# A change to a kernel

A Trainium2 kernel in raw Bass. Each change is traced through the code before it is run; then its result is given, and at the end why.

## The inputs

From the reference program:

~~~python
kernel_name = 'mk_adaln_attn_ffn_d2_seqx_r8_0fa919'
~~~

The reference program's inputs, by name, type and shape:

~~~text
x: float32 [16, 128, 128]
cond_8: float32 [16, 8]
L0_cond_skill_gate: float32 [8, 128, 512]
L0_cond_skill_up: float32 [8, 128, 512]
L0_cond_skill_down: float32 [8, 512, 128]
L0_cond_shared_gate: float32 [128, 512]
L0_cond_shared_up: float32 [128, 512]
L0_cond_shared_down: float32 [512, 128]
L0_attn_key_in: float32 [256, 4, 128]
L0_attn_value_in: float32 [256, 4, 128]
L0_attn_ln_g: float32 [128]
L0_attn_ln_b: float32 [128]
L0_attn_Wu: float32 [256, 128]
L0_attn_bu: float32 [256]
L0_attn_Wv: float32 [256, 128]
L0_attn_bv: float32 [256]
L0_attn_Wb: float32 [128, 128]
L0_attn_bb: float32 [128]
L0_attn_qqw: float32 [128]
L0_attn_qqb: float32 [128]
L0_attn_qkw: float32 [128]
L0_attn_qkb: float32 [128]
L0_attn_lqw: float32 [128]
L0_attn_lqb: float32 [128]
L0_attn_lkw: float32 [128]
L0_attn_lkb: float32 [128]
L0_attn_Wo: float32 [128, 256]
L0_attn_bo: float32 [128]
L0_attn_w_rel: float32 [127]
L0_cond2_W_base: float32 [128, 128]
L0_cond2_b_base: float32 [128]
L0_cond2_As: float32 [8, 16, 128]
L0_cond2_Bs: float32 [8, 128, 16]
L0_ffn_w_gate: float32 [384, 128]
L0_ffn_w_up: float32 [384, 128]
L0_ffn_w_down: float32 [128, 384]
L1_cond_weight: float32 [8, 128, 128]
L1_cond_mask: float32 [128, 128]
L1_cond_bias: float32 [128]
L1_attn_weight_q: float32 [128, 128]
L1_attn_weight_k: float32 [128, 128]
L1_attn_weight_v: float32 [128, 128]
L1_attn_theta: float32 [128]
L1_cond2_W_up: float32 [8, 256, 128]
L1_cond2_b_up: float32 [8, 256]
L1_cond2_W_gate: float32 [8, 256, 128]
L1_cond2_b_gate: float32 [8, 256]
L1_cond2_W_down: float32 [8, 128, 256]
L1_cond2_b_down: float32 [8, 128]
L1_ffn_sim_matrix: float32 [128, 16]
L1_ffn_gates: float32 [16]
L1_ffn_q_proj: float32 [16, 128, 128]
L1_ffn_k_proj: float32 [16, 128, 128]
L1_ffn_v_proj: float32 [16, 128, 128]
L1_ffn_o_proj: float32 [16, 128, 128]
~~~

## The kernel

This version passes the check below. Parts that the changes do not touch are left out, as marked.

~~~python
from contextlib import ExitStack
import numpy as np
import concourse.bass as bass
from concourse import mybir
F32 = mybir.dt.float32
F16 = mybir.dt.float16
BF16 = mybir.dt.bfloat16
I32 = mybir.dt.int32
I16 = mybir.dt.int16
U16 = mybir.dt.uint16
ALU = mybir.AluOpType
ACT = mybir.ActivationFunctionType
X_AX = mybir.AxisListType.X
NB, S, D = 16, 128, 128
# ... lines 15 to 23 left out
QMAX = 32767.0
# ... lines 25 to 28 left out
CI = {n: i for i, n in enumerate(COLS)}
PK0 = {"WuT": (0, 256), "WvT": (256, 512), "WbT": (512, 640), "WbsT": (640, 768), "WoT": (768, 1024),
       "As": (1024, 1152), "BsT": (1152, 1280), "WbaseT": (1280, 1408), "relb": (1408, 1536)}
PK1 = {"ident": (0, 128), "decT": (128, 256), "amask": (256, 384), "cos": (384, 400), "sin": (400, 416),
       "condR": (416, 432), "sim": (432, 448), "iota16": (448, 704), "kmask": (704, 720)}
PK1N = 720
PKA = {"iota8": (0, 128), "gates": (128, 144)}
PK2 = {"WqT": (0, 128), "WkT": (128, 256), "Wv1": (256, 384)}
PASSES = ((0, 0), (0, 1), (1, 0))
SPLIT = ((0, 0), (1, 0), (0, 1))
LANES = [
    (("up", 48), ("basemm", 4), ("u0mm", 4), ("u1mm", 4), ("vmm", 8), ("kmm", 4), ("gmm", 8), ("womm", 4), ("loramm", 4),
     ("ffmm", 24), ("ffdown", 12), ("x3mm", 4), ("mlp_up", 16), ("prod_q", 60)),
    (("down", 48), ("weffmm", 4), ("fwt", 3), ("ret_amm", 1), ("wbotmm", 8), ("zmm", 4), ("mlp_down", 16), ("prod_o", 64)),
# ... lines 43 to 49 stand in the diff
    (("route_exp", 2), ("theta", 1), ("q_sh", 4), ("sq", 4), ("rt_exp", 2), ("ptt", 4)),
    (("x_hi", 4), ("wt16", 1), ("wts", 3), ("ot_hi", 4)),
    (("gated", 48), ("weff", 4), ("diag", 4), ("fw_lo", 3), ("sin", 32), ("k", 4), ("g", 8), ("x1", 4), ("l_max", 4), ("l_lo", 4),
# ... lines 53 to 59 stand in the diff
    (("chosen", 5), ("l1p", 1), ("relm", 1), ("cos", 32), ("p16", 8)),
    (("rope", 10), ("p16_hi", 8)),
]
PLACE = {}
for lane in LANES:
    at = 0
    for signal, count in lane:
        PLACE[signal] = (lane[0][0], at)
        at += count
def home(name):
    return PLACE.get(name, (name, 0))
class Eng:
    def __init__(self, e, by_home):
        self.e, self.by_home, self.met = e, by_home, {}
    def wait_ge(self, name, value):
        of, begin = home(name)
        if self.met.get(of, 0) < begin + value:
            self.met[of] = begin + value
            self.e.wait_ge(self.by_home(of), begin + value)
# ... lines 79 to 81 left out
    def next(self):
        self.n += 1
        return self.sems(self.name)
def program(nc, A, out):
    with ExitStack() as ctx:
        def sb(name, shape, dt=F32):
            return ctx.enter_context(nc.sbuf_tensor(name, shape, dt))
        table, newest, raised = {}, {}, {}
        def S(name):
            of, begin = home(name)
            assert begin >= newest.get(of, 0), name
            newest[of] = begin
            raised[name] = raised.get(name, 0) + 1
            return by_home(of)
# ... lines 96 to 99 left out
        BK = [ctx.enter_context(nc.psum_tensor(f"bk{i}", [128, 512], F32)) for i in range(8)]
        RA = sb("RA", [128, 13824])
        RB = sb("RB", [128, 8192])
        RC = sb("RC", [128, 6144])
        STG = sb("STG", [128, 2, 1536])
        XT = sb("XT", [128, N])
        X16 = sb("X16", [128, 2, N], F16)
        QT = sb("QT", [128, N])
        WK = sb("WK", [128, 2, 2048])
        PK0T = sb("PK0T", [128, 1536])
        PK1T = sb("PK1T", [128, PK1N])
        PKAT = sb("PKAT", [128, 144])
        PK2T = sb("PK2T", [128, 384])
        COL = sb("COL", [128, len(COLS)])
        C2B = sb("C2B", [128, 5, 8])
        BV = sb("BV", [3, 256])
        ON3 = sb("ON3", [3, 128], BF16)
        BV3 = sb("BV3", [3, 4, 256], BF16)
        WEFF = sb("WEFF", [128, N])
        WBOT = sb("WBOT", [128, N])
        FW = RB[:, 6656:7808].rearrange("p (k n) -> p k n", k=9)
        FW16 = sb("FW16", [128, 2, 9, 128], F16)
        AW16 = sb("AW16", [128, 2, 640], F16)
        XH = WBOT[:, :].bitcast(F16).rearrange("p (h n) -> p h n", h=2)
        CONDB = sb("CONDB", [128, 16, 8])
        SM = sb("SM", [128, 40, 16])
        SL = RB[:, 1536:3072].rearrange("p (k n) -> p k n", k=12)
        ROPE = sb("ROPE", [128, 8, 16])
        ONESK = sb("ONESK", [128, 128])
        ONES = sb("ONES", [128, 128])
        ATT = sb("ATT", [128, 3, 128])
        WCOL = sb("WCOL", [128, 2, 16])
# ... lines 132 to 138 stand in the diff
        def pk1(n):
            return PK1T[:, PK1[n][0]:PK1[n][1]]
        def pka(n):
            return PKAT[:, PKA[n][0]:PKA[n][1]]
        def pk2(n):
            return PK2T[:, PK2[n][0]:PK2[n][1]]
        def col(n):
            return COL[:, CI[n]:CI[n] + 1]
        def cc(c):
            return slice(512 * c, 512 * c + 512)
        def bb_(b):
            return slice(128 * b, 128 * b + 128)
        def big(j):
# ... lines 152 to 158 left out
        SHW = STG[:, 0, :]
        W16 = STG[:, 1, :].bitcast(F16)
        slots = [RA[:, 1536 * i:1536 * i + 1536] for i in range(9)] + [RC[:, 3072 + 1536 * i:4608 + 1536 * i] for i in range(2)]
        GU16 = RC[:, 0:3072].bitcast(F16).rearrange("p (r h n) -> p r h n", r=3, h=2)
        L1W = RB[:, 4608:5632]
        L1M = RB[:, 5632:6656]
        BSC = WBOT[:, :]
        KRF = RB[:, 7808:8064]
        KR = KRF.rearrange("p (b j) -> p b j", b=16)
        FB = QS[:, 16:52]
# ... lines 169 to 186 left out
        UNITS = len(real)
# ... lines 188 to 193 left out
        def pair_free(k):
            kind, a, _ = order[k]
            return {"mean": ("cent", a + 1), "var": ("var", a + 1)}.get(kind) or ("gated", idx[k] + 1)
        ROUTED, EXP_IN, WEIGHTS, BIASES = 13, 15, 24, 29
        PREP = {"bsc": 1, "kr": 2, "aw": 3, "fb": 6, "fq1": 7, "fq2": 9, "fq": 10, "th": 11, "sn": 12, "on3": 18, "bv": 21}
        ROUTER, EXP_RT = 35, 17
        Q_AT, Q_STEPS = (0, 1, 2, 3, 0), (2, 4, 6, 9, 12)
# ... lines 201 to 207 left out
        XF = X16[:, :, :].rearrange("p a n -> p (a n)").bitcast(F32)
        QK = XF
# ... lines 210 to 216 left out
        LT = XF
        MX = QS
# ... lines 219 to 234 left out
        C2W += [STG[:, i // 2, CE * (i % 2):CE * (i % 2) + CE] for i in range(4)] + [RC[:, CE * i:CE * i + CE] for i in range(8)]
# ... lines 236 to 241 left out
        iota16 = pk1("iota16").rearrange("p (t e) -> p t e", e=16)
        WTS = RA[0:16, 12288:13824]
        WR = [WEFF[:, 512 * i:512 * i + 512] for i in range(4)] + [QT[:, 512 * i:512 * i + 512] for i in range(4)]
        WR += [STG[:, i // 3, 512 * (i % 3):512 * (i % 3) + 512] for i in range(6)] + [PK0T[:, 512 * i:512 * i + 512] for i in range(3)]
# ... lines 246 to 274 left out
        def tensor(e):
# ... lines 276 to 298 left out
            def down(k):
# ... lines 300 to 318 left out
                t.then_inc(S("down"), 1)
# ... lines 320 to 323 left out
            def var(c, bank):
# ... lines 325 to 327 left out
                if c == 2:
                    q.wait_ge("prep", PREP["sn"])
                    t = e.matmul(bank[:, 16:32], ONES[:, :], sm(20), start=True, stop=True)
                t.then_inc(S("varmm"), 1)
            for k in range(NU + 3):
# ... lines 333 to 339 left out
                if k - 3 in idx:
                    down(k - 3)
            q.wait_ge("gated", UNITS)
            def weff(c):
                q.wait_ge("prep", PREP["bsc"])
# ... lines 345 to 352 left out
            for c in range(4):
# ... lines 354 to 357 left out
                e.matmul(BK[2 + c % 2][:, :], ONES[:, :], BSW[:, cc(c)], start=True, stop=True).then_inc(S("rstd"), 1)
            for w, _, dst, name in PROJ:
                for c in range(4):
                    bk = 4 + c
                    q.wait_ge("xn", c + 1)
                    q.wait_ge("prep", PREP["aw"])
# ... lines 364 to 373 left out
                if name == "base":
                    for i in range(3):
                        q.wait_ge("prep", PREP["fq"])
                        q.wait_ge(*(("cent", 4), ("var", 4), ("xg", 3))[i])
                        for kk in range(3):
                            t = e.transpose(BK[i][:, 128 * kk:128 * kk + 128], FW[:, 3 * i + kk, :], pk1("ident"))
                        t.then_inc(S("fwt"), 1)
                    q.wait_ge("prep", PREP["th"])
                    q.wait_ge("base", 3)
                    e.matmul(BK[6][:, 0:128], pk2("WqT"), ATT[:, 1, :], start=True, stop=True).then_inc(S("ret_amm"), 1)
            q.wait_ge("prep", PREP["bv"])
            for t2 in range(8):
                bk = t2 % 4
                q.wait_ge(*(("fw_lo", bk + 1) if t2 < 3 else ("xg", 4) if t2 == 3 else ("v", t2 - 3)))
                for h in range(2):
                    o = BK[bk][:, 256 * h:256 * h + 256]
                    for n, (wp, xp) in enumerate(SPLIT):
                        e.matmul(o, xnv[xp][:, 2 * t2 + h, :], AW16[:, wp, 256:512], start=(n == 0), stop=False)
                    t = e.matmul(o, ON3[:, :], BV3[:, 3, :], start=False, stop=True)
                t.then_inc(S("vmm"), 1)
            for c in range(4):
                q.wait_ge("sin", 32)
                q.wait_ge(*(("v", 5 + c) if c < 2 else ("kadd", c - 1)))
# ... lines 397 to 403 stand in the diff
                    q.wait_ge("v", 8)
                    if c < 2:
                        q.wait_ge("u1", 2)
                    else:
                        q.wait_ge("g", 2 * (c - 2) + ch + 1)
# ... lines 409 to 414 stand in the diff
                for ch in range(2):
                    t = e.matmul(BK[6 + c % 2][:, :], pk0("WoT")[:, 128 * ch:128 * ch + 128], U[ch][:, cc(c)], start=(ch == 0), stop=(ch == 1))
# ... lines 417 to 451 stand in the diff
                    t = e.matmul(BK[p % 7][:, :], FW16[:, wp, 3 * wi + j, :], LH[xp][:, cc(c)], start=(n == 0), stop=(n == 2))
# ... lines 453 to 459 stand in the diff
                    q.wait_ge("fw_lo", 3)
                    if j == 0:
                        q.wait_ge("ff", 24)
                    for n, (wp, xp) in enumerate(PASSES):
                        t = e.matmul(BK[c][:, :], FW16[:, wp, 6 + j, :], OH[j][xp][:, cc(c)], start=(j == 0 and n == 0), stop=(j == 2 and n == 2))
                    t.then_inc(S("ffdown"), 1)
            def x3mm(c):
                q.wait_ge("x2", c + 1)
                q.wait_ge("wbot", 8)
                q.wait_ge(*(("ff", 24) if c < 2 else ("x3", c - 1)))
                for i in range(4):
                    t = e.matmul(BK[4 + c % 2][:, bb_(i)], WBOT[:, bb_(4 * c + i)], XT[:, bb_(4 * c + i)], start=True, stop=True)
                t.then_inc(S("x3mm"), 1)
# ... lines 473 to 510 left out
            def logits(c):
# ... lines 512 to 518 left out
                for t_ in range(4 * c, 4 * c + 4):
                    t = e.matmul(bank[:, 256 + t_:257 + t_], XSQ[:, bb_(t_)], ONES[:, 0:1], start=True, stop=True)
# ... lines 521 to 525 left out
            for b in range(4, 18):
# ... lines 527 to 531 left out
                if b == 15:
                    q.wait_ge("w2", 2)
# ... lines 534 to 542 left out
            def product(n):
                c, e1 = n // 16, n % 16
                q.wait_ge("zlo", n + 1)
                q.wait_ge("p16", 8)
# ... lines 547 to 566 left out
            def attend(c, i):
# ... lines 568 to 574 left out
                elif i == 1:
                    q.wait_ge("exp", 4 * c + 4)
                    q.wait_ge("turned", c + 1)
                    for b in range(4):
                        t = e.transpose(BK[5][:, bb_(b)], PP[:, bb_(4 * c + b)], pk1("ident"))
                    t.then_inc(S("pttmm"), 1)
                elif i == 2:
# ... lines 582 to 586 left out
                else:
                    q.wait_ge(*(("ptt", c) if c else ("wts", 3)))
                    for b in range(4):
                        t = e.transpose(BK[5][:, bb_(b)], XT[:, bb_(4 * c + b)], pk1("ident"))
# ... lines 591 to 600 left out
            for k in range(STEPS):
# ... lines 602 to 605 left out
                if k == TURN:
                    for c in (1, 2, 3):
                        q.wait_ge("router", 2 * ROUTER)
                        q.wait_ge("x5", 4)
                        for i in range(4):
                            t = e.transpose(BK[2 + c][0:16, bb_(i)], RW[:, 4 * c + i, :], pk1("ident"))
# ... lines 612 to 619 left out
        def scalar(e):
# ... lines 621 to 625 left out
            def x_hi(c):
                q.wait_ge(("x0", "x1in", "x2in", "x3in")[c], 16)
                e.activation(X16[:, 0, cc(c)], XT[:, cc(c)], ACT.Copy).then_inc(S("x_hi"), 1)
            def sh_hi(h):
                q.wait_ge(f"sh{h}", 16)
                o = 768 * h
                e.activation(W16[:, o:o + 768], SHW[:, o:o + 768], ACT.Copy, scale=WS).then_inc(S("sh_hi"), 1)
            def gu_hi(u):
# ... lines 634 to 637 left out
                e.activation(GU16[:, u % 3, 0, :], w[:, 0:1024], ACT.Copy, scale=WS).then_inc(S("gu_hi"), 1)
# ... lines 639 to 644 left out
            e.activation(QS[:, 1:2], QS[:, 0:1], ACT.Exp).then_inc(S("theta"), 1)
            sh_hi(1)
            x_hi(1)
            for k in range(NU + 3):
                if k in idx:
                    u = idx[k]
                    if SHARED <= u + 2 < UNITS:
# ... lines 652 to 656 left out
                elif k < NU and order[k][0] == "mean":
                    c = order[k][1]
                    q.wait_ge("cent", c + 1)
                    e.activation(SQ[:, cc(c)], QT[:, cc(c)], ACT.Square).then_inc(S("sq"), 1)
                if k - 1 in idx and idx[k - 1] < SHARED:
                    u = idx[k - 1]
                    q.wait_ge("gated", u + 1)
                    if u >= 3:
                        q.wait_ge("down", u - 2)
                    e.activation(H16[:, u % 3, 0, :], hf[u % 3], ACT.Copy).then_inc(S("h_hi"), 1)
                if k < 2:
                    x_hi(2 + k)
                if k == 23:
                    q.wait_ge("pk0", 16)
                    e.activation(AW16[:, 0, :], PK0T[:, 0:640], ACT.Copy, scale=AS).then_inc(S("aw_hi"), 1)
                if k - 3 in idx and order[k - 3][0] == "sh" and order[k - 3][2] == 3:
                    g = order[k - 3][1]
                    q.wait_ge("down", idx[k - 3] + 1)
                    e.activation(QT[:, cc(g)], BK[6 + g % 2][:, :], ACT.Copy, scale=1.0 / WS).then_inc(S("q_sh"), 1)
            q.wait_ge("cent", 4)
# ... lines 677 to 679 left out
            e.activation(RQ[:, 8:9], ONES[:, 0:1], ACT.Silu)
# ... lines 681 to 684 left out
            for _, b, dst, name in PROJ:
                for c in range(4):
                    q.wait_ge(name + "mm", c + 1)
                    e.activation(dst[:, cc(c)], BK[4 + c][:, :], ACT.Silu, bias=col(b), scale=1.0 / AS).then_inc(S(name), 1)
                if name == "base":
                    for i in range(3):
                        q.wait_ge("fwt", i + 1)
                        rows = BK[i][:, 0:384].rearrange("p (k n) -> p k n", k=3)
                        e.activation(FW16[:, 0, 3 * i:3 * i + 3, :], rows, ACT.Copy, scale=WS).then_inc(S("fw_hi"), 1)
                    q.wait_ge("ret_amm", 1)
                    e.activation(ATT[:, 2, :], BK[6][:, 0:128], ACT.Copy).then_inc(S("ret_a"), 1)
            for t2 in range(8):
                q.wait_ge("vmm", t2 + 1)
                q.wait_ge("var", 4)
                e.activation(VT[:, 2 * t2:2 * t2 + 2, :], BK[t2 % 4][:, :].rearrange("p (t f) -> p t f", t=2), ACT.Silu, scale=1.0 / AS).then_inc(S("v"), 1)
            def wbot(o):
# ... lines 701 to 713 stand in the diff
                e.activation(L16[:, cc(c)], LT[:, cc(c)], ACT.Identity, scale=rq(0)).then_inc(S("l16"), 1)
            q.wait_ge("ffs", 1)
            for p in range(24):
                wi, j, c = p // 12, p // 4 % 3, p % 4
                q.wait_ge("ffmm", p + 1)
                e.activation((UP, GT)[wi][j][:, cc(c)], BK[p % 7][:, :], ACT.Identity, scale=SLW).then_inc(S("ff"), 1)
            q.wait_ge("pka", 16)
            e.activation(SIG, pka("gates"), ACT.Sigmoid).then_inc(S("sig_gates"), 1)
            for i, (j, h) in enumerate(pieces):
                q.wait_ge("gate16", i + 1)
                e.activation(GT[j][:, h], G16[j][:, h], ACT.Sigmoid, scale=QS[:, 61:62]).then_inc(S("sigmoid"), 1)
                q.wait_ge("sigmoid", i + 1)
                q.wait_ge("l_lo", 4)
                e.activation(S16[j][:, h], GT[j][:, h], ACT.Copy, scale=65536.0).then_inc(S("sig16"), 1)
            for j in range(3):
                q.wait_ge("quant", Q_STEPS[2])
                e.activation(U16Q[j], UP[j], ACT.Identity, scale=rq(2)).then_inc(S("up16"), 1)
            for i, (j, h) in enumerate(pieces):
                if i:
                    q.wait_ge("quant", Q_STEPS[3])
                    e.activation(G16[j][:, h], GT[j][:, h], ACT.Identity, scale=rq(3)).then_inc(S("gated16"), 1)
            for j in range(3):
                for c in range(4):
                    q.wait_ge("quant", Q_STEPS[4])
# ... lines 738 to 741 left out
            def z(c):
                q.wait_ge("zmm", c + 1)
                e.activation(ZT[:, cc(c)], BK[0][:, :], ACT.Copy).then_inc(S("z"), 1)
            def vv(c):
                q.wait_ge("vvmm", c + 1)
                e.activation(VV[:, cc(c)], BK[1][:, :], ACT.Copy).then_inc(S("vv"), 1)
            def su(b):
                q.wait_ge("mlp_up", b + 1)
                q.wait_ge("route", BIASES)
                q.wait_ge("o_lo", 12)
# ... lines 752 to 769 left out
                           (su, 2), (su, 3), (su, 4)):
                job(n)
            for b in range(5, 20):
                if b < 16:
                    su(b)
                if b in (6, 10, 14, 18):
                    x5((b - 6) // 4)
                if b == 11:
                    router_exp(0, 1)
                if b == 16:
                    q.wait_ge("turn0", 1)
                    e.activation(WT16, BK[1][0:32, :], ACT.Copy).then_inc(S("wt16"), 1)
            for k in range(STEPS):
# ... lines 783 to 788 stand in the diff
                    e.activation(ZH[:, r, 0, :], zf[r], ACT.Copy).then_inc(S("z_hi"), 1)
                if k == 6:
                    router_exp(1, 4)
                if k == SEND:
                    for c in (1, 2, 3):
                        q.wait_ge("turnw", c)
                        e.activation(WTS[:, 512 * c - 512:512 * c], BK[2 + c][0:16, :], ACT.Copy).then_inc(S("wts"), 1)
                if k - 1 in attention:
                    c, i = attention[k - 1]
                    if i == 1:
                        q.wait_ge("pttmm", c + 1)
                        e.activation(PTT[:, cc(c)], BK[5][:, :], ACT.Copy).then_inc(S("ptt"), 1)
                    elif i == 2:
                        q.wait_ge("otmm", c + 1)
                        e.activation(OT16[:, 0, cc(c)], BK[4][:, :], ACT.Copy).then_inc(S("ot_hi"), 1)
                    elif i == 3:
                        q.wait_ge("xtmm", c + 1)
                        e.activation(XT[:, cc(c)], BK[5][:, :], ACT.Copy).then_inc(S("turned"), 1)
                if k in attention and attention[k][1] == 0:
                    c = attention[k][0]
                    q.wait_ge("nm", 2 * c + 2)
# ... lines 810 to 813 left out
                if k >= LAG and k < NI + LAG and (k - LAG) % 16 == 15:
                    c = (k - LAG) // 16
                    q.wait_ge("qkvmm", 3 * c + 1)
                    e.activation(QP[:, cc(c)], BK[0][:, :], ACT.Copy).then_inc(S("qv_out"), 1)
                    q.wait_ge("qkvmm", 3 * c + 3)
                    e.activation(VS[:, cc(c)], BK[2][:, :], ACT.Copy).then_inc(S("qv_out"), 1)
        def vector(e):
            q = Eng(e, by_home)
            route, prep, root = Steps(S, "route"), Steps(S, "prep"), Steps(S, "root")
            tt, ts, stt, red = e.tensor_tensor, e.tensor_scalar, e.scalar_tensor_tensor, e.tensor_reduce
            def then(chain):
                q.wait_ge(chain.name, chain.n)
            def over8(ap):
                return ap.unsqueeze(2).to_broadcast([128, 16, 8])
            def first_max(lg, m, eq, ix, oh):
                red(m, lg, X_AX, ALU.max).then_inc(route.next(), 1)
# ... lines 830 to 834 left out
                red(ix, eq, X_AX, ALU.min).then_inc(route.next(), 1)
# ... lines 836 to 838 left out
            e.memset(ONES[:, :], 1.0).then_inc(S("const"), 1)
# ... lines 840 to 846 left out
            ts(SM[:, 1:4:2, :], SM[:, 1:4:2, :], -92.0, -99.0, ALU.min, ALU.max).then_inc(route.next(), 1)
            then(route)
            ts(EIX[:, :, :], SM[:, 1:4:2, :], 99.0, 128.0, ALU.add, ALU.mult).then_inc(route.next(), 1)
# ... lines 850 to 866 left out
            ts(QS[:, 0:1], col("theta"), 0.0, None, ALU.mult).then_inc(S("theta0"), 1)
            sh_lo(1)
            x_lo(1)
            def routing():
                q.wait_ge("route_exp", 2)
                red(sm(6), sl8(5), X_AX, ALU.add).then_inc(route.next(), 1)
# ... lines 873 to 886 left out
                tt(SM[:, 10:12, :], SM[:, 7:9, :], sm(9).unsqueeze(1).to_broadcast([128, 2, 16]), ALU.mult).then_inc(route.next(), 1)
                yield
                then(route)
                ts(SM[:, 12:14, :], SM[:, 10:12, :], 1.0 / 12, None, ALU.mult).then_inc(route.next(), 1)
# ... lines 891 to 895 left out
                ts(WCOL[:, :, :], SM[:, 10:12, :], 1.0 / WS, None, ALU.mult).then_inc(route.next(), 1)
                assert route.n == WEIGHTS
                yield
                for k in range(5):
                    q.wait_ge("chosen", k + 1)
                    red(BSEL[:, k, :], sl8(6 + k), X_AX, ALU.add).then_inc(route.next(), 1)
                    yield
                assert route.n == BIASES
            def prep_lora():
                q.wait_ge("pk0", 16)
                q.wait_ge("pk1", 16)
                condR = pk1("condR").unsqueeze(2)
                stt(BSC.rearrange("p (b o) -> p b o", b=16), pk0("BsT").unsqueeze(1).to_broadcast([128, 16, 128]), 2.0,
                    condR.to_broadcast([128, 16, 128]), ALU.mult, ALU.mult).then_inc(prep.next(), 1)
                tt(KR, pk1("kmask").unsqueeze(1).to_broadcast([128, 16, 16]), condR.to_broadcast([128, 16, 16]), ALU.mult).then_inc(prep.next(), 1)
                assert prep.n == PREP["kr"]
            def prep_attn():
                q.wait_ge("aw_hi", 1)
                stt(AW16[:, 1, :], PK0T[:, 0:640], AS, AW16[:, 0, :], ALU.mult, ALU.subtract).then_inc(prep.next(), 1)
                assert prep.n == PREP["aw"]
            def prep_fw(part):
                if part == 0:
                    q.wait_ge("fw", 16)
                    red(FB, fw3, X_AX, ALU.max, apply_absolute_value=True).then_inc(prep.next(), 1)
                    then(prep)
                    ts(FB, FB, 1.0 / 7.0, 1e-12, ALU.mult, ALU.max).then_inc(prep.next(), 1)
                    then(prep)
                    e.reciprocal(FR, FB).then_inc(prep.next(), 1)
                elif part == 1:
                    then(prep)
                    tt(fw3, fw3, FR.unsqueeze(2).to_broadcast([128, 36, 32]), ALU.mult).then_inc(prep.next(), 1)
                elif part == 2:
                    then(prep)
                    ts(fw3, fw3, MAGIC, MAGIC, ALU.add, ALU.subtract).then_inc(prep.next(), 1)
                    then(prep)
                    ts(fw3, fw3, -8.0, 7.0, ALU.max, ALU.min).then_inc(prep.next(), 1)
                else:
                    then(prep)
                    tt(fw3, fw3, FB.unsqueeze(2).to_broadcast([128, 36, 32]), ALU.mult).then_inc(prep.next(), 1)
                    assert prep.n == PREP["fq"]
            def prep_theta():
                q.wait_ge("theta", 1)
                q.wait_ge("pk2", 16)
                ts(ATT[:, 1, :], pk2("WkT"), QS[:, 1:2], QS[:, 1:2], ALU.mult, ALU.mult).then_inc(prep.next(), 1)
                tt(sm(20), pk1("sim"), pk1("sim"), ALU.mult).then_inc(prep.next(), 1)
                assert prep.n == PREP["sn"]
            def prep_bv():
# ... lines 943 to 951 left out
                ts(ON3[:, :], ONES[0:3, :], AS, None, ALU.mult).then_inc(prep.next(), 1)
                assert prep.n == PREP["on3"]
                idt = pk1("ident")
                then(prep)
                ts(BV3[:, 3, :], BV3[:, 0, :], idt[0:3, 0:1], None, ALU.mult).then_inc(prep.next(), 1)
# ... lines 957 to 959 left out
                assert prep.n == PREP["bv"]
            def centred(c, bank):
                q.wait_ge("mean", c + 1)
                q.wait_ge("xq", c + 1)
                tt(QT[:, cc(c)], QT[:, cc(c)], bank[:, :], ALU.subtract).then_inc(S("cent"), 1)
            def variance(c, bank):
# ... lines 966 to 968 left out
                ts(LNV[:, 4 * c:4 * c + 4], bank[:, 0:4], 1e-5, None, ALU.add).then_inc(S("var"), 1)
            ahead = routing()
            for k in range(NU + 3):
                if k < NU:
# ... lines 973 to 975 left out
                    elif kind == "var":
                        variance(a, BK[2 * (k % 3)])
                    else:
                        u = idx[k]
                        if SHARED <= u + 2 < UNITS:
# ... lines 981 to 984 left out
                        if u >= 3:
                            q.wait_ge("h_lo" if u - 3 < SHARED else "down", u - 2)
# ... lines 987 to 1006 left out
                if k - 3 in idx:
                    kind, a, j = order[k - 3]
                    if kind == "ex" and j == 1 and a % 4 == 3:
                        g = a // 4
                        q.wait_ge("down", idx[k - 3] + 1)
# ... lines 1012 to 1016 left out
            def weff(c):
                q.wait_ge("weffmm", c + 1)
                tt(four(WEFF[:, cc(c)]), four(BK[2 + c % 2][:, :]), pk0("WbaseT").unsqueeze(1).to_broadcast([128, 4, 128]), ALU.add).then_inc(S("weff"), 1)
# ... lines 1020 to 1026 left out
            ts(SM[:, 16:18, :], SM[:, 14:16, :], 0.0, None, ALU.add).then_inc(S("norm0"), 1)
            q.wait_ge("norm_sqrt", 1)
            ts(SM[:, 18:20, :], SM[:, 18:20, :], 1e-12, None, ALU.max).then_inc(root.next(), 1)
            then(root)
            e.reciprocal(NRM, SM[:, 18:20, :]).then_inc(root.next(), 1)
            then(root)
            tt(NRM, NRM, SM[:, 16:18, :], ALU.mult).then_inc(root.next(), 1)
            then(root)
            tt(NRM, NRM, SM[:, 18:20, :], ALU.add).then_inc(root.next(), 1)
            then(root)
            ts(NRM, NRM, 0.5, 1e-12, ALU.mult, ALU.max).then_inc(root.next(), 1)
            then(root)
            e.reciprocal(NRM, NRM).then_inc(root.next(), 1)
            then(root)
            def diag(c):
                q.wait_ge("down", UNITS)
                q.wait_ge("q", 4)
                tt(BSW[:, cc(c)].rearrange("p (t n) -> p t n", t=4), pk1("ident").unsqueeze(1).to_broadcast([128, 4, 128]),
                   LNS[:, 4 * c:4 * c + 4].unsqueeze(2).to_broadcast([128, 4, 128]), ALU.mult).then_inc(S("diag"), 1)
# ... lines 1046 to 1059 left out
            tt(SNT, pk1("sim"), NRM[:, 1, :], ALU.mult).then_inc(S("sn"), 1)
# ... lines 1061 to 1071 left out
            e.tensor_copy(ID16, pk1("ident")).then_inc(S("id16"), 1)
            for c in range(4):
# ... lines 1074 to 1077 left out
                stt(kt, BK[c % 2][:, :].rearrange("p (t n) -> p t n", t=4), 1.0 / 64, ATT[:, 0, :].unsqueeze(1).to_broadcast([128, 4, 128]),
                    ALU.mult, ALU.add).then_inc(S("kadd"), 1)
                q.wait_ge("kadd", c + 1)
                stt(kt, kt, 0.0, kt, ALU.max, ALU.mult).then_inc(S("k"), 1)
            for c in range(4):
                for ch in range(2):
                    q.wait_ge("gmm", 2 * c + ch + 1)
                    q.wait_ge("u1", 4)
                    uv = U[ch].rearrange("p (m t) -> p t m", t=16)[:, 4 * c:4 * c + 4, :]
                    tt(uv, uv, BK[2 + 2 * (c % 2) + ch][:, :].rearrange("p (t m) -> p t m", t=4), ALU.mult).then_inc(S("g"), 1)
            for c in range(4):
                q.wait_ge("womm", c + 1)
                q.wait_ge("xq", c + 1)
                stt(XT[:, cc(c)], BK[6 + c % 2][:, :], col("bo"), XT[:, cc(c)], ALU.add, ALU.add).then_inc(S("x1"), 1)
            def absmax(dst, src):
# ... lines 1093 to 1106 stand in the diff
                if unit is not None:
                    ts(rq(b), rq(b), unit, QMAX, ALU.mult, ALU.mult).then_inc(quant.next(), 1)
                    then(quant)
                assert quant.n == Q_STEPS[i]
            for c in range(4):
                q.wait_ge("lora", c + 1)
                q.wait_ge("fw_lo", 3)
# ... lines 1114 to 1120 stand in the diff
                q.wait_ge("l16", c + 1)
                e.tensor_copy(LH[0][:, cc(c)], L16[:, cc(c)]).then_inc(S("l_hi"), 1)
                q.wait_ge("l_hi", c + 1)
                tt(LH[1][:, cc(c)], L16[:, cc(c)], LH[0][:, cc(c)], ALU.subtract).then_inc(S("l_lo"), 1)
            for p in range(24):
                wi, j, c = p // 12, p // 4 % 3, p % 4
                q.wait_ge("ff", p + 1)
# ... lines 1128 to 1134 stand in the diff
                q.wait_ge("l_lo", 4)
                ts(G16[j][:, h], GT[j][:, h], rq(1), None, ALU.mult).then_inc(S("gate16"), 1)
            quant_part(2, MX[:, 0:12])
            for i, (j, h) in enumerate(pieces):
# ... lines 1139 to 1145 stand in the diff
                    quant_scale(2)
# ... lines 1147 to 1153 stand in the diff
            ts(G16[j][:, h], GT[j][:, h], rq(3), None, ALU.mult).then_inc(S("gated16_0"), 1)
            for i, (j, h) in enumerate(pieces):
                q.wait_ge(*(("gated16", i) if i else ("gated16_0", 1)))
                q.wait_ge("up16", j + 1)
                tt(GT[j][:, h], G16[j][:, h], U16Q[j][:, h], ALU.mult).then_inc(S("ot_ff"), 1)
                q.wait_ge("ot_ff", i + 1)
                absmax(MX[:, 30 + i:31 + i], GT[j][:, h]).then_inc(S("o_max"), 1)
# ... lines 1161 to 1167 stand in the diff
                for c in range(4):
                    n = 4 * j + c + 1
                    q.wait_ge("o16", n)
                    e.tensor_copy(OH[j][0][:, cc(c)], G16[j][:, cc(c)]).then_inc(S("o_hi"), 1)
                    q.wait_ge("o_hi", n)
                    tt(OH[j][1][:, cc(c)], G16[j][:, cc(c)], OH[j][0][:, cc(c)], ALU.subtract).then_inc(S("o_lo"), 1)
            for c in range(4):
                q.wait_ge("ffdown", 9 + c)
                q.wait_ge("ffs", 4)
                stt(XT[:, cc(c)], BK[c][:, :], SLW, XT[:, cc(c)], ALU.mult, ALU.add).then_inc(S("x2"), 1)
            def pp(c):
                q.wait_ge("ppmm", c + 1)
                tt(four(PT[:, cc(c)]), four(BK[2][:, :]), pk1("decT").unsqueeze(1).to_broadcast([128, 4, 128]), ALU.mult).then_inc(S("pp"), 1)
# ... lines 1181 to 1190 left out
            def router(c0, c1):
# ... lines 1192 to 1198 left out
                def b16(ap):
                    return ap.unsqueeze(2).to_broadcast([128, nt, 16])
                yield
                q.wait_ge("logits", c1)
                ts(sq, v, 1e-30, None, ALU.max).then_inc(rt.next(), 1)
                yield
                then(rt)
                ts(nr.bitcast(I32), sq.bitcast(I32), -0.5, 1597463007.0, ALU.mult, ALU.add).then_inc(rt.next(), 1)
# ... lines 1207 to 1218 left out
                ts(nr, nr, 1e12, None, ALU.min).then_inc(rt.next(), 1)
# ... lines 1220 to 1225 left out
                tt(L, L, SIG.unsqueeze(1).to_broadcast([128, nt, 16]), ALU.subtract).then_inc(rt.next(), 1)
                yield
                for src, m, ix, oh in ((L, m1, j1, O1), (L2, m2, j2, O2)):
                    if src is L2:
# ... lines 1230 to 1233 left out
                    red(m, src, X_AX, ALU.max).then_inc(rt.next(), 1)
                    yield
                    if src is L:
                        then(rt)
                        ts(rm, m1, 0.0, None, ALU.max).then_inc(rt.next(), 1)
# ... lines 1239 to 1242 left out
                    if src is L2:
                        then(rt)
                    tt(EQ, src, b16(m), ALU.is_equal).then_inc(rt.next(), 1)
# ... lines 1246 to 1250 left out
                    red(ix, EQ, X_AX, ALU.min).then_inc(rt.next(), 1)
# ... lines 1252 to 1256 left out
                ts(inn, m1, 0.0, None, ALU.is_le).then_inc(rt.next(), 1)
# ... lines 1258 to 1272 left out
                red(su1, GA, X_AX, ALU.add).then_inc(rt.next(), 1)
# ... lines 1274 to 1293 left out
            ts(W2[:, :, 0:16], w0, 2048.0, None, ALU.mult).then_inc(S("w2"), 1)
            q.wait_ge("w2", 1)
            stt(W2[:, :, 16:32], w0, 2048.0, W2[:, :, 0:16], ALU.mult, ALU.subtract).then_inc(S("w2"), 1)
# ... lines 1297 to 1312 left out
            for k in range(STEPS):
# ... lines 1314 to 1329 left out
                if k in attention and attention[k][1] == 0:
# ... lines 1331 to 1333 left out
                    red(NM[:, sl], four(BK[4][:, :]), X_AX, ALU.max).then_inc(S("nm"), 1)
                    q.wait_ge("nm", 2 * c + 1)
                    ts(NM[:, sl], NM[:, sl], -ISC, None, ALU.mult).then_inc(S("nm"), 1)
                if k - 1 in attention and attention[k - 1][1] == 2:
# ... lines 1338 to 1344 left out
                    tt(RW[:, sl, :], RW[:, sl, :], RS[:, sl].unsqueeze(2).to_broadcast([128, 4, 16]), ALU.mult).then_inc(S("rw"), 1)
# ... lines 1346 to 1352 left out
        def gpsimd(e):
# ... lines 1354 to 1356 left out
            for k in range(5):
                e.tensor_tensor(sl8(6 + k), sl8(1), C2B[:, k, :].unsqueeze(1).to_broadcast([128, 16, 8]), ALU.mult).then_inc(S("chosen"), 1)
            q.wait_ge("l1w", 16)
            q.wait_ge("l1m", 16)
            e.tensor_tensor(L1W, L1W, L1M, ALU.mult).then_inc(S("l1p"), 1)
            q.wait_ge("pk1", 16)
            q.wait_ge("col", 16)
            cosT, sinT = pk1("cos"), pk1("sin")
# ... lines 1365 to 1371 left out
                e.tensor_tensor(ROPE[:, o + 2, :], ROPE[:, o + 2, :], ROPE[:, o + 3, :], ALU.add).then_inc(S("rope"), 1)
            q.wait_ge("pk0", 16)
            e.tensor_tensor(ATT[:, 0, :], pk0("relb"), pk1("amask"), ALU.add).then_inc(S("relm"), 1)
            q.wait_ge("rope", 10)
            q.wait_ge("down", UNITS)
            q.wait_ge("q", 4)
            for c in range(4):
                q.wait_ge("base", c + 1)
                for l in range(4 * c, 4 * c + 4):
                    for o, dst in ((0, QQ), (4, QK)):
                        e.tensor_scalar(dst[:, bb_(l)], BASE[:, bb_(l)], ROPE[:, o, l:l + 1], ROPE[:, o + 2, l:l + 1], ALU.mult, ALU.add).then_inc(S("cos"), 1)
            q.wait_ge("sin", 32)
            q.wait_ge("fw_lo", 3)
# ... lines 1385 to 1391 stand in the diff
                q.wait_ge("p16_hi", i + 1)
                e.tensor_tensor(lo, src, hi, ALU.subtract).then_inc(S("p16"), 1)
        def sync(e):
            q = Eng(e, by_home)
            e.dma_start(CONDB[:, :, :], A["condB"]).then_inc(S("cond"), 16)
            e.dma_start(SHW[:, 0:768], A["w0"][:, 0:768]).then_inc(S("sh0"), 16)
            e.dma_start(XT[:, cc(0)], A["xT"][:, cc(0)]).then_inc(S("x0"), 16)
            e.dma_start(SHW[:, 768:1536], A["w0"][:, 768:1536]).then_inc(S("sh1"), 16)
            for c in range(1, 4):
                e.dma_start(XT[:, cc(c)], A["xT"][:, cc(c)]).then_inc(S(f"x{c}in"), 16)
            row = {}
            q.wait_ge("route", ROUTED)
            for g in range(4):
# ... lines 1405 to 1408 left out
            def fetch(u):
                n = u - SHARED
                to, sem, _ = slot(u)
                if n >= NS:
                    q.wait_ge("down", u - NS + 1)
                e.dma_start(to, A["wx"][bass.ds(row[n // 2, n % 2], 128), :]).then_inc(S(sem), 16)
            for n in range(6):
                fetch(SHARED + n)
            e.dma_start(PK1T[:, :], A["pk1"]).then_inc(S("pk1"), 16)
            e.dma_start(PK0T[:, :], A["pk0"]).then_inc(S("pk0"), 16)
            e.dma_start(FW[:, :, :], A["fw"]).then_inc(S("fw"), 16)
            e.dma_start(L1W, A["l1w"]).then_inc(S("l1w"), 16)
            e.dma_start(L1M, A["l1m"]).then_inc(S("l1m"), 16)
            e.dma_start(PK2T[:, :], A["pk2"]).then_inc(S("pk2"), 16)
            for u in range(SHARED + 6, UNITS):
                fetch(u)
            q.wait_ge("rstd", 4)
            for c in range(4):
# ... lines 1427 to 1446 stand in the diff
            e.dma_start(wd.ap(), WTS).then_inc(S("wst"), 16)
            def spread(c, e1):
                row = bass.AP(tensor=wd, offset=e1 * 1536 + 512 * (c - 1), ap=[[0, 128], [1, 512]])
                e.dma_start(WR[16 * (c % 2) + e1], row).then_inc(S(f"wr{8 * (c % 2) + e1 // 2}"), 16)
            q.wait_ge("wst", 16)
            q.wait_ge("mlp_down", 16)
            for c in (1, 2):
                for e1 in range(16):
                    spread(c, e1)
            for e1 in range(16):
                q.wait_ge("weighed", 16 + e1 + 1)
                spread(3, e1)
            for c in range(4):
# ... lines 1460 to 1475 left out
def layout(i):
    f = np.float32
    g = {k: np.asarray(v) for k, v in i.items()}
    A = {}
    A["xT"] = g["x"].reshape(N, D).T
    A["condB"] = np.broadcast_to(g["cond_8"][None], (128, 16, 8))
    def moe(gate, up, down):
        parts = [gate.reshape(128, 4, 128), up.reshape(128, 4, 128), down.reshape(4, 128, 128).transpose(1, 0, 2)]
# ... lines 1484 to 1503 left out
    p1 = {"ident": np.eye(128, dtype=f),
# ... lines 1505 to 1510 left out
    A["pk1"] = np.concatenate([p1[k] for k in PK1], 1)
# ... lines 1512 to 1523 left out
    A["c2b"] = np.stack([g[d + "up"][:, :128].T, g[d + "up"][:, 128:].T, g[d + "gate"][:, :128].T, g[d + "gate"][:, 128:].T, g[d + "down"].T], 1)
# ... lines 1525 to 1530 left out
    per = [np.concatenate([g[w + "up"][e].T, g[w + "gate"][e].T, g[w + "down"][e].T.reshape(2, 128, 128).transpose(1, 0, 2).reshape(128, 256)], 1)
           for e in range(8)]
    A["w1"] = np.concatenate(per, 0)
    A["w2"] = np.concatenate([g["L1_ffn_" + k].transpose(1, 0, 2).reshape(128, 2048) for k in ("q_proj", "k_proj", "v_proj", "o_proj")], 1)
# ... lines 1535 to 1542 left out
    A = {k[3:]: nc.dram_tensor(k, v.shape, mybir.dt.from_np(v.dtype), kind="ExternalInput").ap() for k, v in arrays.items()}
# ... lines 1544 to 1547 left out
~~~

## The check

Each version is built for the chip and then run in the instruction-level simulator with its race detector on. The run must end, and the outputs must be finite and agree with the reference within bounds. A version can fail by a data race, a semaphore race, a deadlock, NaN or inf, wrong values, a read of memory that it has not written, or a refusal by the build. The simulator fills memory that was never written with NaN and refuses most reads of bytes that still belong to an earlier tile. The race detector takes semaphore waits and drains, with what follows from them, as order. Queue order serves between TensorE's matmuls and transposes, except in the row-tile case below; on another engine it does not order a compute instruction's write after an earlier compute instruction's read, whatever the distance. It also counts as data races, when nothing orders them, two engines on one PSUM bank and 32-partition quadrant, reads included; two matmuls from different row tiles of one tiling mode into one bank and quadrant; and two Pool instructions in which different Q7 cores both read or both write the same 16 partitions, the cores being counted from each operand's start partition. A wait on an engine's compute instruction covers its earlier compute instructions. Most reads of SBUF or PSUM bytes last written under another tensor's name are refused, padding included.

## Change 1, to the kernel above

~~~diff
--- before.py
+++ after.py
@@ -43,7 +43,7 @@
     (("mean", 4), ("rstd", 4), ("vvmm", 4), ("turn0", 1), ("qkvmm", 12)),
     (("varmm", 4), ("ppmm", 4), ("logits", 4), ("turnw", 3), ("scores", 4)),
     (("x4mm", 4), ("spread", 16), ("xtmm", 4)),
-    (("quant_mm", 10), ("pttmm", 4)),
+    (("quant_mm", 5), ("pttmm", 4)),
     (("gelu", 48), ("base", 4), ("u0", 4), ("u1", 4), ("v", 8), ("lora", 4), ("ff", 24), ("up16", 3), ("o16", 12), ("x3", 4), ("su", 16), ("z_hi", 64)),
     (("h_hi", 16), ("norm_sqrt", 1), ("fw_hi", 3), ("ret_a", 1), ("wbot", 8), ("l16", 4), ("sig_gates", 1), ("sigmoid", 4), ("gated16", 3), ("z", 4), ("x5", 4), ("qv_out", 8)),
     (("aw_hi", 1), ("xn_hi", 4), ("sig16", 4), ("vv", 4), ("sqr", 4), ("exp", 16)),
@@ -53,7 +53,7 @@
      ("ff_max", 24), ("gate16", 4), ("gated_ff", 4), ("ot_ff", 4), ("o_lo", 12), ("x2", 4), ("pp", 4), ("w2", 2), ("weighed", 64)),
     (("h_lo", 16), ("xg", 4), ("kadd", 4), ("l_hi", 4), ("g2_max", 4), ("gated16_0", 1), ("o_max", 4), ("o_hi", 12), ("x4", 4), ("zlo", 64)),
     (("q", 4), ("norm0", 1), ("xn", 4), ("sn", 1), ("part_max", 5), ("rs", 4)),
-    (("cent", 4), ("root", 6), ("row_max", 5), ("nm", 8)),
+    (("cent", 4), ("root", 6), ("whole_max", 5), ("nm", 8)),
     (("const", 2), ("sh_lo", 2), ("sim_sq", 1), ("ffs", 4), ("k_out", 4)),
     (("x_lo", 4), ("xq", 4), ("quant", 12), ("ot_lo", 4)),
     (("route", 29), ("router", 70), ("rw", 4)),
@@ -132,7 +132,6 @@
         EIX = sb("EIX", [128, 2, 16], I32)
         BSEL = sb("BSEL", [128, 5, 16])
         QS = sb("QS", [128, 64])
-        ROW = sb("ROW", [1, 16])
         RQ = sb("RQ", [128, 10])
         def pk0(n):
             return PK0T[:, PK0[n][0]:PK0[n][1]]
@@ -397,7 +396,14 @@
                 for i in range(4):
                     t = e.matmul(BK[c % 2][:, bb_(i)], qkv[:, 4 * c + i, :], qqv[:, 4 * c + i, :], start=True, stop=True)
                 t.then_inc(S("kmm"), 1)
-            for c in range(4):
+            def wbot(o):
+                q.wait_ge("l1p", 1)
+                q.wait_ge("prep", PREP["kr"])
+                q.wait_ge(*(("wbot", o - 1) if o >= 2 else ("kadd", 4)))
+                e.matmul(BK[o % 2][:, 0:256], L1W[:, 128 * o:128 * o + 128], KRF, start=True, stop=True).then_inc(S("wbotmm"), 1)
+            for c in range(4):
+                for o in ((), (), (0, 1, 2), (3, 4, 5))[c]:
+                    wbot(o)
                 for ch in range(2):
                     bk = 2 + 2 * (c % 2) + ch
                     q.wait_ge("k", c + 1)
@@ -409,6 +415,8 @@
                     for i in range(4):
                         t = e.matmul(BK[bk][:, bb_(i)], VT[:, 4 * c + i, 128 * ch:128 * ch + 128], KT[:, 4 * c + i, :], start=True, stop=True)
                     t.then_inc(S("gmm"), 1)
+            for o in (6, 7):
+                wbot(o)
             for c in range(4):
                 q.wait_ge("g", 8)
                 q.wait_ge(*(("u1", 3 + c) if c < 2 else ("x1", c - 1)))
@@ -417,35 +425,21 @@
                 t.then_inc(S("womm"), 1)
             for c in range(4):
                 q.wait_ge("x1", c + 1)
-                q.wait_ge("k", 4)
+                q.wait_ge(*(("wbot", 7 + c) if c < 2 else ("k", 4)))
                 for i in range(4):
                     t = e.matmul(BK[c][:, bb_(i)], WEFF[:, bb_(4 * c + i)], XT[:, bb_(4 * c + i)], start=True, stop=True)
                 t.then_inc(S("loramm"), 1)
-            def wbot(o):
-                q.wait_ge("l1p", 1)
-                q.wait_ge("prep", PREP["kr"])
-                if o >= 2:
-                    q.wait_ge("wbot", o - 1)
-                e.matmul(BK[4 + o % 2][:, 0:256], L1W[:, 128 * o:128 * o + 128], KRF, start=True, stop=True).then_inc(S("wbotmm"), 1)
             def quant_turn(i):
                 q.wait_ge("part_max", i + 1)
-                e.transpose(BK[7][0:1, 0:128], QS[:, 56 + Q_AT[i]:57 + Q_AT[i]], pk1("ident")).then_inc(S("quant_mm"), 1)
-            def quant_spread(i):
-                q.wait_ge("row_max", i + 1)
-                e.matmul(BK[7][:, 128:129], ONES[0:1, :], ROW[:, Q_AT[i]:Q_AT[i] + 1], start=True, stop=True).then_inc(S("quant_mm"), 1)
-            for o in range(4):
-                wbot(o)
+                e.transpose(BK[7][:, 0:128], QS[:, 56 + Q_AT[i]:57 + Q_AT[i]].to_broadcast([128, 128]), pk1("ident")).then_inc(S("quant_mm"), 1)
             q.wait_ge("x1", 4)
             quant_turn(0)
-            for o in range(4, 8):
-                wbot(o)
-            quant_spread(0)
             for p in range(24):
                 wi, j, c = p // 12, p // 4 % 3, p % 4
                 q.wait_ge("l_lo", c + 1)
                 q.wait_ge("fw_lo", wi + 1)
                 if p < 7:
-                    q.wait_ge(*(("lora", p + 1) if p < 4 else ("wbot", p + 3) if p < 6 else ("x1", 3)))
+                    q.wait_ge(*(("lora", p + 1) if p < 4 else ("g", 8) if p < 6 else ("x1", 3)))
                 else:
                     q.wait_ge("ff", p - 6)
                 for n, (wp, xp) in enumerate(PASSES):
@@ -453,7 +447,6 @@
                 t.then_inc(S("ffmm"), 1)
             for i in range(1, 5):
                 quant_turn(i)
-                quant_spread(i)
             for j in range(3):
                 for c in range(4):
                     q.wait_ge("o_lo", 4 * j + c + 1)
@@ -701,13 +694,13 @@
                 q.wait_ge("wbotmm", o + 1)
                 q.wait_ge("sin", 32)
                 e.activation(WBOT[:, :].rearrange("p (b o j) -> p b o j", b=16, o=8)[:, :, o, :],
-                             BK[4 + o % 2][:, 0:256].rearrange("p (b j) -> p b j", b=16), ACT.Copy).then_inc(S("wbot"), 1)
+                             BK[o % 2][:, 0:256].rearrange("p (b j) -> p b j", b=16), ACT.Copy).then_inc(S("wbot"), 1)
+            for o in range(8):
+                wbot(o)
             for c in range(4):
                 q.wait_ge("loramm", c + 1)
                 q.wait_ge("k", 4)
                 e.activation(LT[:, cc(c)], BK[c][:, :], ACT.Identity, bias=col("b_base")).then_inc(S("lora"), 1)
-            for o in range(8):
-                wbot(o)
             for c in range(4):
                 q.wait_ge("quant", Q_STEPS[0])
                 q.wait_ge("x1", 4)
@@ -783,6 +776,7 @@
                 if k < NI:
                     r = k % 4
                     q.wait_ge("weighed", k + 1)
+                    q.wait_ge("p16", 8)
                     if k >= 4:
                         c, e1 = (k - 4) // 16, (k - 4) % 16
                         q.wait_ge(*(("prod_q", 15 * c + e1 + 1) if e1 < 15 else ("qkvmm", 3 * c + 3)))
@@ -1093,14 +1087,14 @@
                 return red(dst, src, X_AX, ALU.max, apply_absolute_value=True)
             def quant_part(i, parts):
                 red(QS[:, 56 + Q_AT[i]:57 + Q_AT[i]], parts, X_AX, ALU.max).then_inc(S("part_max"), 1)
-            def quant_row(i):
-                q.wait_ge("quant_mm", 2 * i + 1)
-                red(ROW[:, Q_AT[i]:Q_AT[i] + 1], BK[7][0:1, 0:128], X_AX, ALU.max).then_inc(S("row_max"), 1)
+            def quant_whole(i):
+                q.wait_ge("quant_mm", i + 1)
+                red(QS[:, 48 + i:49 + i], BK[7][:, 0:128], X_AX, ALU.max).then_inc(S("whole_max"), 1)
             quant = Steps(S, "quant")
             def quant_scale(i, unit=None):
                 k, b = 60 + Q_AT[i], Q_AT[i]
-                q.wait_ge("quant_mm", 2 * i + 2)
-                ts(QS[:, k:k + 1], BK[7][:, 128:129], 1.0 / QMAX if unit is None else unit, 1e-12, ALU.mult, ALU.max).then_inc(quant.next(), 1)
+                q.wait_ge("whole_max", i + 1)
+                ts(QS[:, k:k + 1], QS[:, 48 + i:49 + i], 1.0 / QMAX if unit is None else unit, 1e-12, ALU.mult, ALU.max).then_inc(quant.next(), 1)
                 then(quant)
                 e.reciprocal(rq(b), QS[:, k:k + 1]).then_inc(quant.next(), 1)
                 then(quant)
@@ -1114,7 +1108,7 @@
                 absmax(MX[:, c:c + 1], LT[:, cc(c)]).then_inc(S("l_max"), 1)
             q.wait_ge("l_max", 4)
             quant_part(0, MX[:, 0:4])
-            quant_row(0)
+            quant_whole(0)
             quant_scale(0)
             ts(SLW, QS[:, 60:61], 1.0 / WS, None, ALU.mult).then_inc(S("ffs"), 1)
             for c in range(4):
@@ -1128,7 +1122,7 @@
                 absmax(MX[:, 12 * wi + 4 * j + c:12 * wi + 4 * j + c + 1], (UP, GT)[wi][j][:, cc(c)]).then_inc(S("ff_max"), 1)
             q.wait_ge("ff_max", 24)
             quant_part(1, MX[:, 12:24])
-            quant_row(1)
+            quant_whole(1)
             quant_scale(1)
             ts(U2, QS[:, 61:62], 1.0 / 65536, 1.0 / QMAX, ALU.mult, ALU.mult).then_inc(S("ffs"), 1)
             for i, (j, h) in enumerate(pieces):
@@ -1139,7 +1133,7 @@
                 q.wait_ge("sig16", i + 1)
                 tt(GT[j][:, h], G16[j][:, h], S16[j][:, h], ALU.mult).then_inc(S("gated_ff"), 1)
                 if i == 0:
-                    quant_row(2)
+                    quant_whole(2)
                 q.wait_ge("gated_ff", i + 1)
                 absmax(MX[:, 24 + i:25 + i], GT[j][:, h]).then_inc(S("g2_max"), 1)
                 if i == 0:
@@ -1147,7 +1141,7 @@
             q.wait_ge("g2_max", 4)
             q.wait_ge("ffs", 2)
             quant_part(3, MX[:, 24:28])
-            quant_row(3)
+            quant_whole(3)
             quant_scale(3, U2)
             ts(U3, QS[:, 62:63], QS[:, 63:64], 1.0 / QMAX, ALU.mult, ALU.mult).then_inc(S("ffs"), 1)
             j, h = pieces[0]
@@ -1161,7 +1155,7 @@
             q.wait_ge("o_max", 4)
             q.wait_ge("ffs", 3)
             quant_part(4, MX[:, 30:34])
-            quant_row(4)
+            quant_whole(4)
             quant_scale(4, U3)
             ts(SLW, QS[:, 60:61], 1.0 / WS, None, ALU.mult).then_inc(S("ffs"), 1)
             for j in range(3):
@@ -1385,7 +1379,8 @@
             q.wait_ge("wbot", 8)
             q.wait_ge("route", BIASES)
             for i in range(8):
-                src = STG[:, (9 + i) % 2, 0:1024]
+                src = XF[:, 1024 * (i % 2):1024 * (i % 2) + 1024]
+                q.wait_ge(*(("l_lo", 4) if i < 4 else ("o_lo", 12)))
                 hi, lo = P16[:, 0, 1024 * i:1024 * i + 1024], P16[:, 1, 1024 * i:1024 * i + 1024]
                 q.wait_ge(f"w2_{i % 2}", 16 * (i // 2 + 1))
                 e.tensor_scalar(hi, src, 1.0, 1.0, ALU.mult, ALU.mult).then_inc(S("p16_hi"), 1)
@@ -1427,20 +1422,21 @@
                 q.wait_ge("base", c + 1)
                 e.dma_start(BSW[0:64, cc(c)], BASE[64:128, cc(c)]).then_inc(S(f"swap{c}"), 16)
                 e.dma_start(BSW[64:128, cc(c)], BASE[0:64, cc(c)]).then_inc(S(f"swap{c}"), 16)
-            for i in range(8):
-                if i >= 2:
-                    q.wait_ge("p16", i - 1)
-                e.dma_start(STG[:, (9 + i) % 2, 0:1024], A["w2"][:, 1024 * i:1024 * i + 1024]).then_inc(S(f"w2_{i % 2}"), 16)
-            for b in (12, 13, 14, 15, 8, 9, 10, 11, 0, 1, 2, 3, 4, 5, 6, 7):
-                if b >= 12:
-                    q.wait_ge("down", UNITS)
-                elif b >= 8:
-                    q.wait_ge("ot_ff", 4)
-                elif b < 4:
-                    q.wait_ge("ffs", 3)
-                else:
-                    q.wait_ge("p16", 8)
+            def halve(i):
+                q.wait_ge(*(("p16", i - 1) if i >= 2 else ("l16", 4)))
+                e.dma_start(XF[:, 1024 * (i % 2):1024 * (i % 2) + 1024], A["w2"][:, 1024 * i:1024 * i + 1024]).then_inc(S(f"w2_{i % 2}"), 16)
+            def chosen(b):
                 e.dma_start(C2W[b], A["w1"][bass.ds(row[b, 0], 128), :]).then_inc(S(f"c2w{b}"), 16)
+            q.wait_ge("down", UNITS)
+            for b in (12, 13, 14, 15, 4, 5, 6, 7):
+                chosen(b)
+            for i in range(6):
+                halve(i)
+            for b in (0, 1, 2, 3, 8, 9, 10, 11):
+                q.wait_ge(*(("ffs", 3) if b < 4 else ("ot_ff", 4)))
+                chosen(b)
+            halve(6)
+            halve(7)
             q.wait_ge("x2", 4)
             e.dma_start(SEL, A["sel"]).then_inc(S("sel"), 16)
             q.wait_ge("wts", 3)
~~~

### Trace

1. Hunks in order.
- LANES: `quant_mm` goes from 10 to 5; `row_max` becomes `whole_max`, 5.
- `ROW` is removed.
- TensorE: `wbot` moves from BK[4 + o % 2] to BK[o % 2], into and behind the gmm loop. loramm waits on `wbot`. `quant_turn` writes a whole [128,128] block in BK[7]; `quant_spread` goes. ffmm p = 4, 5 waits on `g`.
- ScalarE: `wbot` reads BK[o % 2] and precedes `lora`. `z_hi` gains a `p16` wait.
- VectorE: `quant_whole` writes QS columns 48 to 52; `quant_scale` reads them.
- Pool: the w2 staging source moves from STG to XF, with `l_lo`/`o_lo` waits.
- Sync: `halve` fills XF; C2W loads are reordered, and 4 to 7 no longer wait for `p16`.

2. Do the lane counts and order hold? TensorE raises `quant_mm` through five `quant_turn` calls, then `pttmm`. VectorE raises `whole_max` for i = 0..4, between `root` and `nm`. `wbotmm` sits between `ret_amm` and `zmm`, and its new place is still between them. Scalar `wbot` sits between `ret_a` and `l16`, also kept; `lora` is in another lane. The assertion in `S` holds.

3. Does wbotmm overwrite a bank still being read? kmm uses BK[c % 2], last read by `kadd` 3 and 4. wbot(0) and wbot(1) wait on `("kadd", 4)`. wbot(2) waits on `wbot` 1, the evacuation of o = 0 from BK0; wbot(5) waits on `wbot` 4, o = 3 in BK1; wbot(7) waits on `wbot` 6, o = 5 in BK1. Meanwhile ScalarE reads the other bank. gmm uses BK2 to BK5. No bank meets two engines.

4. Do the following users of the banks wait? loramm c = 0 writes BK0 after `wbot` 7 (o = 6), c = 1 writes BK1 after `wbot` 8 (o = 7). c = 2, 3 write BK2 and BK3, whose gmm data were read by `g`; womm already made TensorE wait on `g` 8. ffmm p = 4, 5 writes BK4 and BK5, last used by gmm c = 3 and covered by `("g", 8)`. p = 6 keeps `x1` 3 for BK6. Each moved wait names the true last reader.

5. Can the new order lock up? wbot(2), inside gmm c = 2, needs scalar `wbot` 1. ScalarE reaches it after the eight `v` items, whose vmm were issued earlier, and needs `sin` 32, which kmm also needed. `l1p` comes from an early Pool instruction. wbot(3..5) sit before gmm c = 3, and wbot(6, 7) after it; none of the scalar evacuations needs gmm or womm. ScalarE then reaches `lora`, which needs loramm, issued after all eight. The order closes without a cycle.

6. Is WBOT overwritten too soon, since XH and BSC lie in it? XH is read by the projections and, through `xnv`, by vmm, BSC by weff. All are TensorE instructions ahead of wbotmm, and the scalar write waits on `wbotmm` o+1, which covers them. Its later readers, x3mm, wait on `wbot` 8.

7. Does the broadcast transpose give the maximum? The input is QS[:, 56+Q] with step 0 over 128 columns, so out[i, j] = in[j, i] = part[j] for every i. Each of 128 partitions then receives all 128 partial maxima, and the X reduction yields the same global maximum. The fp32 input and output stay in SBUF and PSUM as TensorE needs. The 128 columns take 512 bytes of BK7. The Trainium skill's "TensorE: Matmul & The Clock Gate" lists column steps from -1,023 to 1,024 for the fast weight load, so step 0 is not excluded there, and fp32 does not use that load anyway.

8. Is BK7 ordered? quant_turn(0) waits on `x1` 4 for the womm data and on `part_max` 1. quant_turn(i) waits on `part_max` i+1, raised by VectorE after quant_whole(i-1), whose completion VectorE awaited through `whole_max` in quant_scale(i-1). quant_whole(i) waits on `quant_mm` i+1. For i = 4: five against five turns. Both sides close.

9. Are QS columns 48 to 52 free? FB is QS[:, 16:52], last read at `prep` 10, and `prep_bv` later waits on `prep`. MX reaches column 33; the parts use 56 to 59 and the scales 60 to 63. `whole_max` orders the write before the `ts` read. Definitions of U2, U3 and SLW are left out; nothing printed puts them at 48 to 52.

10. Did VectorE or ScalarE lose an order with the spread? `quant_mm` 2 used to follow wbotmm 8 on TensorE. Now `quant_mm` 1 follows wbotmm and loramm too, and `quant_mm` 2 follows ffmm 24. The transitive cover over L1W and LH is kept.

11. Is XF free for staging? It carries QK and then LT. halve(0) and halve(1) wait on `l16` 4, the last LT read; `l_max` reads precede it through `quant`. halve(2) waits on `p16` 1, meaning item 0 is converted; halve(7) waits on `p16` 6, item 5. `w2_1` reaches 16, 32, 48, 64, each refill issued after Pool met the previous value. So neither the buffer nor the counter races.

12. Does the Pool/sync exchange end? Items 0..3 need only `l_lo` 4, so `p16` 4 arrives and halve(5) issues. Item 4 waits on `o_lo` 12, which needs ffmm, VectorE and ScalarE work but no later DMA. Sync goes through `ffs` 3 and `ot_ff` 4, then halve(6) at `p16` 5 and halve(7) at `p16` 6. Nothing before `o_lo` waits on C2W or `p16`.

13. Who next writes XF? The added `q.wait_ge("p16", 8)` before `z_hi` protects ZH, four slots of two 512-element F16 planes, 8 KiB, exactly XF's size. The aliases of ZH, ZT, VV and XSQ are left out, so whether another writer enters XF earlier cannot be read.

14. Are C2W 4 to 7 safe without `p16`? They are the four 768-column STG pieces. STG held SHW and W16, read by the shared units, and `("down", UNITS)` covers those. The w2 staging no longer uses STG, so the dropped wait has nothing to protect. C2W 0 to 3 and 8 to 11 keep `ffs` 3 and `ot_ff` 4.

15. No printed line yields a fault. The riskiest new access is the w2 DMA into XF, closed at its start by `("l16", 4)` and at its end by the `p16` wait before `z_hi`; a hidden alias of XF or of QS 48 to 52 remains the doubt. The forecast is a pass.

Verdict before the run: it passes the check (chance of passing: 82 in 100).

### Result

The version passed the check. It also gave the right result on a Trainium2 chip.

## Why change 1 passed

A near version failed with a data race:

~~~text
RaceCondition: Single-core race (core 0)
WRITE(X16) without proper synchronization with prior op READ(X16) which is Pool instruction #68, but this WRITE is only synchronized with Pool instructions through #66.
Prior Instruction I-631 :  PL TensorTensor wait:S[rope]>=17 out=[dt.float16@RB_set+14336:[[16384, 128], [1, 1024]]] in=[dt.float32@X16_set:[[2048, 128], [1, 1024]], dt.float16@RB_set+6144:[[16384, 128], [1, 1024]]] op=AluOpType.subtract  update:S[chosen]++1
Current Instruction I-1213 : ACT Activation wait:S[gated]>=174 out=[dt.float16@X16_set:[[4096, 128], [1, 512]]] in=[dt.float32@RA_set+10240:[[13824, 128], [1, 512]], 0, 1, 0] func=ActivationFunctionType.Copy  update:S[gelu]++1
~~~

From that version to this one:

~~~diff
--- before.py
+++ after.py
@@ -777,4 +777,5 @@
                     r = k % 4
                     q.wait_ge("weighed", k + 1)
+                    q.wait_ge("p16", 8)
                     if k >= 4:
                         c, e1 = (k - 4) // 16, (k - 4) % 16
~~~

The easiest place to break is the move of the w2 staging from `STG` into `XF`, a view of `X16`. Its bytes are next taken by `ZH`, whose definition is not printed; the message places it in `X16`. The line that keeps this right is `q.wait_ge("p16", 8)` before `z_hi`.

In the near version that line is absent. The message's `rope>=17` is ten `rope` plus `p16_hi` 7, so I-631 is the Pool subtract of item 6, reading the first 1024 floats of `X16`. I-1213 waits for `gated>=174`; `weighed` begins at 173 in that lane, so it is `z_hi` at k = 0, writing the first 512 F16 elements of the same memory. Each item is two Pool instructions, so #66 is item 5's subtract. That bound agrees with `halve(7)` waiting on `p16` 6, the likely source of the partial order. The `p16` 8 wait in `product` comes after `zlo`, so it cannot hold back `z_hi` at k = 0 to 3; only from k = 4 does `z_hi` wait on `prod_q`.

With the line, all eight subtracts have finished before slot 0 is written. The deciding rule comes from the check and the message: a write needs a wait covering an earlier read on another engine. Before change 1 the staging lay in `STG`, so `z_hi` met no w2 read in `XF`. The chip result was right; the near version on a chip: not run.

The trace in hindsight. The forecast was right. Step 13 decided it: it names the added `p16` wait and puts `ZH`, 8 KiB, on `XF`. Step 11 supports it with the refill counts. Step 13 inferred the overlap of `ZH` and `XF` from the size, since the definition is left out; the message confirms it for slot 0. Step 6 rested on `xnv` and the `weff` body, step 9 on U2, U3, SLW and `FR`, and step 14 on the head of `C2W` and on `CE`; all of these are left out. The pass leaves no sign of another early writer into `XF` or of a clash at QS 48 to 52. The trace did not work out which Pool reads the remaining waits would have missed: those of items 6 and 7.

To carry over. When a staging buffer moves onto memory that a later phase reuses, check that the first later write waits for the last staged reads. Refill waits of a two-half ring stop two items short of the end.
